# Pacing of the dispatched row gathers in the second layer's mixture-of-experts phase

A Trainium2 kernel in raw Bass, reviewed for correctness before it was run.

## The reference

~~~python
import numpy as np
import jax
import jax.numpy as jnp
def _softmax(x, axis=-1):
    return jax.nn.softmax(x, axis=axis)
def _gelu(x):
    return jax.nn.gelu(x, approximate=True)
def _silu(x):
    return jax.nn.silu(x)
def _sigmoid(x):
    return jax.nn.sigmoid(x)
def _layernorm(x, axis=-1, eps=1e-05):
    m = jnp.mean(x, axis=axis, keepdims=True)
    v = jnp.var(x, axis=axis, keepdims=True)
    return (x - m) / jnp.sqrt(v + eps)
def _scatter_add(tgt, idx, src, axis=0):
    return tgt.at[idx].add(src)
def _segment_sum(src, seg, n):
    return jax.ops.segment_sum(src, seg, n)
kernel_name = 'mk_adaln_d2_jaxref_r8_2b1cf7'
def setup_inputs(seed: int=0):
    np.random.seed(seed)
    _w = jnp.asarray
    def _L0_attn_setup():
        import jax, jax.numpy as jnp
        import numpy as np
        NUM_HEADS = 16
        EPS = 1e-06
        def elu_plus_one(x):
            return jax.nn.elu(x) + 1.0
        key = jax.random.key(seed)
        ks = jax.random.split(key, 9)
        B, L, E = (4, 512, 128)
        s = 1.0 / np.sqrt(E)
        return {'query': jax.random.normal(ks[0], (B, L, E), jnp.float32), 'Wq': jax.random.normal(ks[1], (E, E), jnp.float32) * s, 'bq': jax.random.normal(ks[2], (E,), jnp.float32) * 0.01, 'Wk': jax.random.normal(ks[3], (E, E), jnp.float32) * s, 'bk': jax.random.normal(ks[4], (E,), jnp.float32) * 0.01, 'Wv': jax.random.normal(ks[5], (E, E), jnp.float32) * s, 'bv': jax.random.normal(ks[6], (E,), jnp.float32) * 0.01, 'Wo': jax.random.normal(ks[7], (E, E), jnp.float32) * s, 'bo': jax.random.normal(ks[8], (E,), jnp.float32) * 0.01}
    _L0_attn_in = _L0_attn_setup()
    def _L0_ffn_setup():
        import jax, jax.numpy as jnp
        import numpy as np
        H, E, DFF = (128, 8, 512)
        key = jax.random.key(seed)
        ks = jax.random.split(key, 7)
        s = lambda *shape: 1.0 / np.sqrt(shape[-2] if len(shape) > 1 else shape[-1])
        x = jax.random.normal(ks[0], (2, 256, H), dtype=jnp.float32)
        Wr = jax.random.normal(ks[1], (H, E), dtype=jnp.float32) * (1.0 / np.sqrt(H))
        br = jnp.zeros((E,), dtype=jnp.float32)
        W1 = jax.random.normal(ks[2], (E, H, DFF), dtype=jnp.float32) * (1.0 / np.sqrt(H))
        b1 = jnp.zeros((E, DFF), dtype=jnp.float32)
        W2 = jax.random.normal(ks[3], (E, DFF, H), dtype=jnp.float32) * (1.0 / np.sqrt(DFF))
        b2 = jnp.zeros((E, H), dtype=jnp.float32)
        return {'x': x, 'Wr': Wr, 'br': br, 'W1': W1, 'b1': b1, 'W2': W2, 'b2': b2}
    _L0_ffn_in = _L0_ffn_setup()
    _L0_c = _w((lambda *s: np.random.randn(*s).astype(np.float32) * 0.05)(4, 128))
    _L0_wmod = _w((lambda *s: np.random.randn(*s).astype(np.float32) * 0.05)(128, 6 * 128) * 128 ** (-0.5))
    def _L1_attn_setup():
        import jax, jax.numpy as jnp
        import numpy as np
        NUM_HEAD = 16
        D_Q = 64
        D_KV = 64
        ROPE_BASE = 10000.0
        def _cos_sin(seq_len, dim):
            pos = jnp.arange(seq_len, dtype=jnp.float32)[:, None]
            ids = jnp.arange(dim // 2, dtype=jnp.float32)
            theta = ROPE_BASE ** (-2.0 * ids) / (dim // 2)
            r = pos * theta[None, :]
            return (jnp.cos(r), jnp.sin(r))
        def _rope(x, cos, sin):
            b, s, d = x.shape
            xv = x.reshape(b, s, d // 2, 2)
            x0, x1 = (xv[..., 0], xv[..., 1])
            out = jnp.stack([x0 * cos - x1 * sin, x1 * cos + x0 * sin], axis=-1)
            return out.reshape(b, s, d)
        key = jax.random.key(seed)
        ks = jax.random.split(key, 10)
        d_model, d_q, d_kv = (128, D_Q, D_KV)
        b, s = (2, 256)
        w = lambda k, i, o: jax.random.normal(k, (i, o), dtype=jnp.float32) * 0.02
        return {'x': jax.random.normal(ks[0], (b, s, d_model), dtype=jnp.float32), 'Wd_q_w': w(ks[1], d_model, d_q), 'Wd_q_b': jnp.zeros((d_q,), jnp.float32), 'Wu_q_w': w(ks[2], d_q, d_model), 'Wu_q_b': jnp.zeros((d_model,), jnp.float32), 'Wq_r_w': w(ks[3], d_q, d_model), 'Wq_r_b': jnp.zeros((d_model,), jnp.float32), 'Wk_r_w': w(ks[4], d_model, d_model), 'Wk_r_b': jnp.zeros((d_model,), jnp.float32), 'Wd_kv_w': w(ks[5], d_model, d_kv), 'Wd_kv_b': jnp.zeros((d_kv,), jnp.float32), 'Wu_k_w': w(ks[6], d_kv, d_model), 'Wu_k_b': jnp.zeros((d_model,), jnp.float32), 'Wu_v_w': w(ks[7], d_kv, d_model), 'Wu_v_b': jnp.zeros((d_model,), jnp.float32), 'Wo_w': w(ks[8], d_model, d_model), 'Wo_b': jnp.zeros((d_model,), jnp.float32)}
    _L1_attn_in = _L1_attn_setup()
    def _L1_ffn_setup():
        import jax, jax.numpy as jnp
        import numpy as np
        B, S, H = (2, 256, 128)
        N, F, SF, K = (16, 128, 512, 1)
        key = jax.random.key(seed)
        ks = jax.random.split(key, 7)
        std = 0.02
        return {'hidden_states': jax.random.normal(ks[0], (B, S, H), dtype=jnp.float32), 'router_w': jax.random.normal(ks[1], (N, H), dtype=jnp.float32) * std, 'gate_up_proj': jax.random.normal(ks[2], (N, H, 2 * F), dtype=jnp.float32) * std, 'down_proj': jax.random.normal(ks[3], (N, F, H), dtype=jnp.float32) * std, 'shared_gate_w': jax.random.normal(ks[4], (SF, H), dtype=jnp.float32) * std, 'shared_up_w': jax.random.normal(ks[5], (SF, H), dtype=jnp.float32) * std, 'shared_down_w': jax.random.normal(ks[6], (H, SF), dtype=jnp.float32) * std}
    _L1_ffn_in = _L1_ffn_setup()
    _L1_c = _w((lambda *s: np.random.randn(*s).astype(np.float32) * 0.05)(4, 128))
    _L1_wmod = _w((lambda *s: np.random.randn(*s).astype(np.float32) * 0.05)(128, 6 * 128) * 128 ** (-0.5))
    _d = {'L0_attn_query': _L0_attn_in['query'], 'L0_attn_Wq': _L0_attn_in['Wq'], 'L0_attn_bq': _L0_attn_in['bq'], 'L0_attn_Wk': _L0_attn_in['Wk'], 'L0_attn_bk': _L0_attn_in['bk'], 'L0_attn_Wv': _L0_attn_in['Wv'], 'L0_attn_bv': _L0_attn_in['bv'], 'L0_attn_Wo': _L0_attn_in['Wo'], 'L0_attn_bo': _L0_attn_in['bo'], 'L0_ffn_Wr': _L0_ffn_in['Wr'], 'L0_ffn_br': _L0_ffn_in['br'], 'L0_ffn_W1': _L0_ffn_in['W1'], 'L0_ffn_b1': _L0_ffn_in['b1'], 'L0_ffn_W2': _L0_ffn_in['W2'], 'L0_ffn_b2': _L0_ffn_in['b2'], 'L0_c': _L0_c, 'L0_wmod': _L0_wmod, 'L1_attn_Wd_q_w': _L1_attn_in['Wd_q_w'], 'L1_attn_Wd_q_b': _L1_attn_in['Wd_q_b'], 'L1_attn_Wu_q_w': _L1_attn_in['Wu_q_w'], 'L1_attn_Wu_q_b': _L1_attn_in['Wu_q_b'], 'L1_attn_Wq_r_w': _L1_attn_in['Wq_r_w'], 'L1_attn_Wq_r_b': _L1_attn_in['Wq_r_b'], 'L1_attn_Wk_r_w': _L1_attn_in['Wk_r_w'], 'L1_attn_Wk_r_b': _L1_attn_in['Wk_r_b'], 'L1_attn_Wd_kv_w': _L1_attn_in['Wd_kv_w'], 'L1_attn_Wd_kv_b': _L1_attn_in['Wd_kv_b'], 'L1_attn_Wu_k_w': _L1_attn_in['Wu_k_w'], 'L1_attn_Wu_k_b': _L1_attn_in['Wu_k_b'], 'L1_attn_Wu_v_w': _L1_attn_in['Wu_v_w'], 'L1_attn_Wu_v_b': _L1_attn_in['Wu_v_b'], 'L1_attn_Wo_w': _L1_attn_in['Wo_w'], 'L1_attn_Wo_b': _L1_attn_in['Wo_b'], 'L1_ffn_router_w': _L1_ffn_in['router_w'], 'L1_ffn_gate_up_proj': _L1_ffn_in['gate_up_proj'], 'L1_ffn_down_proj': _L1_ffn_in['down_proj'], 'L1_ffn_shared_gate_w': _L1_ffn_in['shared_gate_w'], 'L1_ffn_shared_up_w': _L1_ffn_in['shared_up_w'], 'L1_ffn_shared_down_w': _L1_ffn_in['shared_down_w'], 'L1_c': _L1_c, 'L1_wmod': _L1_wmod}
    _x0 = _d['L0_attn_query']
    _d['L0_attn_query'] = jax.random.normal(jax.random.fold_in(jax.random.key(seed), 1), (4, 1024, 128), dtype=_x0.dtype)
    del _x0
    return _d
def reference(L0_attn_query, L0_attn_Wq, L0_attn_bq, L0_attn_Wk, L0_attn_bk, L0_attn_Wv, L0_attn_bv, L0_attn_Wo, L0_attn_bo, L0_ffn_Wr, L0_ffn_br, L0_ffn_W1, L0_ffn_b1, L0_ffn_W2, L0_ffn_b2, L0_c, L0_wmod, L1_attn_Wd_q_w, L1_attn_Wd_q_b, L1_attn_Wu_q_w, L1_attn_Wu_q_b, L1_attn_Wq_r_w, L1_attn_Wq_r_b, L1_attn_Wk_r_w, L1_attn_Wk_r_b, L1_attn_Wd_kv_w, L1_attn_Wd_kv_b, L1_attn_Wu_k_w, L1_attn_Wu_k_b, L1_attn_Wu_v_w, L1_attn_Wu_v_b, L1_attn_Wo_w, L1_attn_Wo_b, L1_ffn_router_w, L1_ffn_gate_up_proj, L1_ffn_down_proj, L1_ffn_shared_gate_w, L1_ffn_shared_up_w, L1_ffn_shared_down_w, L1_c, L1_wmod):
    def _L0_attn_ref(query, Wq, bq, Wk, bk, Wv, bv, Wo, bo):
        import jax, jax.numpy as jnp
        import numpy as np
        NUM_HEADS = 16
        EPS = 1e-06
        def elu_plus_one(x):
            return jax.nn.elu(x) + 1.0
        B, L, E = query.shape
        H = NUM_HEADS
        d = E // H
        def proj(x, W, b):
            return jnp.einsum('ble,fe->blf', x, W) + b
        def heads(x):
            return x.reshape(B, L, H, d).transpose(0, 2, 1, 3)
        Q = heads(proj(query, Wq, bq))
        K = heads(proj(query, Wk, bk))
        V = heads(proj(query, Wv, bv))
        phiQ = elu_plus_one(Q)
        phiK = elu_plus_one(K)
        S = jnp.einsum('bhki,bhkj->bhij', phiK, V)
        Z = phiK.sum(axis=-2)
        num = jnp.einsum('bhqi,bhij->bhqj', phiQ, S)
        denom = jnp.einsum('bhqi,bhi->bhq', phiQ, Z)[..., None] + EPS
        context = (num / denom).transpose(0, 2, 1, 3).reshape(B, L, E)
        return jnp.einsum('ble,fe->blf', context, Wo) + bo
    def _L0_ffn_ref(x, Wr, br, W1, b1, W2, b2):
        import jax, jax.numpy as jnp
        import numpy as np
        H, E, DFF = (128, 8, 512)
        B, S, Hd = x.shape
        n_exp = W1.shape[0]
        xt = x.reshape(-1, Hd)
        logits = xt @ Wr + br
        probs = jax.nn.softmax(logits, axis=-1)
        gate = jnp.max(probs, axis=-1)
        idx = jnp.argmax(probs, axis=-1)
        h1 = jnp.maximum(jnp.einsum('th,ehf->etf', xt, W1) + b1[:, None, :], 0.0)
        ye = jnp.einsum('etf,efh->eth', h1, W2) + b2[:, None, :]
        onehot = jax.nn.one_hot(idx, n_exp, dtype=xt.dtype)
        y = jnp.einsum('te,eth->th', onehot, ye) * gate[:, None]
        return y.reshape(B, S, Hd)
    def _L1_attn_ref(x, Wd_q_w, Wd_q_b, Wu_q_w, Wu_q_b, Wq_r_w, Wq_r_b, Wk_r_w, Wk_r_b, Wd_kv_w, Wd_kv_b, Wu_k_w, Wu_k_b, Wu_v_w, Wu_v_b, Wo_w, Wo_b):
        import jax, jax.numpy as jnp
        import numpy as np
        NUM_HEAD = 16
        D_Q = 64
        D_KV = 64
        ROPE_BASE = 10000.0
        def _cos_sin(seq_len, dim):
            pos = jnp.arange(seq_len, dtype=jnp.float32)[:, None]
            ids = jnp.arange(dim // 2, dtype=jnp.float32)
            theta = ROPE_BASE ** (-2.0 * ids) / (dim // 2)
            r = pos * theta[None, :]
            return (jnp.cos(r), jnp.sin(r))
        def _rope(x, cos, sin):
            b, s, d = x.shape
            xv = x.reshape(b, s, d // 2, 2)
            x0, x1 = (xv[..., 0], xv[..., 1])
            out = jnp.stack([x0 * cos - x1 * sin, x1 * cos + x0 * sin], axis=-1)
            return out.reshape(b, s, d)
        b, s, d_model = x.shape
        h = NUM_HEAD
        hd = d_model // h
        scale = jnp.sqrt(jnp.float32(h + D_KV + D_Q))
        def heads(t):
            return t.reshape(b, s, h, hd).transpose(0, 2, 1, 3)
        cos, sin = _cos_sin(s, d_model)
        ct_q = x @ Wd_q_w + Wd_q_b
        qt_c = heads(ct_q @ Wu_q_w + Wu_q_b)
        qt_r = heads(_rope(ct_q @ Wq_r_w + Wq_r_b, cos, sin))
        query = qt_c + qt_r
        ct_kv = x @ Wd_kv_w + Wd_kv_b
        kt_c = heads(ct_kv @ Wu_k_w + Wu_k_b)
        kt_r = heads(_rope(x @ Wk_r_w + Wk_r_b, cos, sin))
        key = kt_c + kt_r
        value = heads(ct_kv @ Wu_v_w + Wu_v_b)
        attn = jnp.einsum('bhqd,bhkd->bhqk', query, key) / scale
        attn = jax.nn.softmax(attn, axis=-1)
        out = jnp.einsum('bhqk,bhkd->bhqd', attn, value)
        out = out.transpose(0, 2, 1, 3).reshape(b, s, d_model)
        return out @ Wo_w + Wo_b
    def _L1_ffn_ref(hidden_states, router_w, gate_up_proj, down_proj, shared_gate_w, shared_up_w, shared_down_w):
        import jax, jax.numpy as jnp
        import numpy as np
        B, S, H = (2, 256, 128)
        N, F, SF, K = (16, 128, 512, 1)
        b, s, h = hidden_states.shape
        hidden = hidden_states.reshape(-1, h)
        t = hidden.shape[0]
        logits = hidden @ router_w.T
        top_vals, top_idx = jax.lax.top_k(logits, K)
        scores = jnp.full_like(logits, -jnp.inf)
        scores = scores.at[jnp.arange(t)[:, None], top_idx].set(top_vals)
        scores = jax.nn.sigmoid(scores.astype(jnp.float32)).astype(hidden.dtype)
        routed_in = hidden[None, :, :] * scores.T[:, :, None]
        gate_up = jnp.einsum('nth,nhf->ntf', routed_in, gate_up_proj)
        gate, up = jnp.split(gate_up, 2, axis=-1)
        routed_out = jnp.einsum('ntf,nfh->nth', up * jax.nn.silu(gate), down_proj)
        expert_sum = routed_out.sum(axis=0)
        shared = jax.nn.silu(hidden @ shared_gate_w.T) * (hidden @ shared_up_w.T) @ shared_down_w.T
        return (shared + expert_sum).reshape(b, s, h)
    x = L0_attn_query
    mod = (_silu(L0_c) @ L0_wmod).reshape(L0_c.shape[0], 6, 1, -1)
    sa, ca, ga, sb, cb, gb = (mod[:, 0], mod[:, 1], mod[:, 2], mod[:, 3], mod[:, 4], mod[:, 5])
    ga = (2 * (ga >= 0) - 1) * jnp.maximum(jnp.abs(ga), 0.25)
    gb = (2 * (gb >= 0) - 1) * jnp.maximum(jnp.abs(gb), 0.25)
    h = _layernorm(x, axis=-1) * (1 + ca) + sa
    x = x + ga * _L0_attn_ref(h, L0_attn_Wq, L0_attn_bq, L0_attn_Wk, L0_attn_bk, L0_attn_Wv, L0_attn_bv, L0_attn_Wo, L0_attn_bo)
    h = _layernorm(x, axis=-1) * (1 + cb) + sb
    x = x + gb * _L0_ffn_ref(h, L0_ffn_Wr, L0_ffn_br, L0_ffn_W1, L0_ffn_b1, L0_ffn_W2, L0_ffn_b2)
    mod = (_silu(L1_c) @ L1_wmod).reshape(L1_c.shape[0], 6, 1, -1)
    sa, ca, ga, sb, cb, gb = (mod[:, 0], mod[:, 1], mod[:, 2], mod[:, 3], mod[:, 4], mod[:, 5])
    ga = (2 * (ga >= 0) - 1) * jnp.maximum(jnp.abs(ga), 0.25)
    gb = (2 * (gb >= 0) - 1) * jnp.maximum(jnp.abs(gb), 0.25)
    h = _layernorm(x, axis=-1) * (1 + ca) + sa
    x = x + ga * _L1_attn_ref(h, L1_attn_Wd_q_w, L1_attn_Wd_q_b, L1_attn_Wu_q_w, L1_attn_Wu_q_b, L1_attn_Wq_r_w, L1_attn_Wq_r_b, L1_attn_Wk_r_w, L1_attn_Wk_r_b, L1_attn_Wd_kv_w, L1_attn_Wd_kv_b, L1_attn_Wu_k_w, L1_attn_Wu_k_b, L1_attn_Wu_v_w, L1_attn_Wu_v_b, L1_attn_Wo_w, L1_attn_Wo_b)
    h = _layernorm(x, axis=-1) * (1 + cb) + sb
    x = x + gb * _L1_ffn_ref(h, L1_ffn_router_w, L1_ffn_gate_up_proj, L1_ffn_down_proj, L1_ffn_shared_gate_w, L1_ffn_shared_up_w, L1_ffn_shared_down_w)
    return x
_drawn_inputs = setup_inputs
def setup_inputs(seed=0):
    import zlib
    import numpy as np
    out = dict(_drawn_inputs(seed))
    spreads = {'L0_ffn_br': (0.0, 0.32),
     'L0_ffn_b1': (0.0, 0.8),
     'L0_ffn_b2': (0.0, 0.8),
     'L1_attn_Wd_q_b': (0.0, 0.8),
     'L1_attn_Wu_q_b': (0.0, 0.8),
     'L1_attn_Wq_r_b': (0.0, 0.8),
     'L1_attn_Wk_r_b': (0.0, 0.8),
     'L1_attn_Wd_kv_b': (0.0, 0.8),
     'L1_attn_Wu_k_b': (0.0, 0.8),
     'L1_attn_Wu_v_b': (0.0, 0.8),
     'L1_attn_Wo_b': (0.0, 0.298)}
    factors = {'L0_attn_Wq': 8.0,
     'L0_attn_bq': 8.0,
     'L0_attn_Wk': 7.021,
     'L0_attn_bk': 8.0,
     'L0_attn_Wv': 5.146,
     'L0_attn_bv': 8.0,
     'L0_attn_Wo': 5.082,
     'L0_attn_bo': 8.0,
     'L1_attn_Wd_q_w': 8.0,
     'L1_attn_Wu_q_w': 8.0,
     'L1_attn_Wq_r_w': 8.0,
     'L1_attn_Wk_r_w': 8.0,
     'L1_attn_Wd_kv_w': 8.0,
     'L1_attn_Wu_k_w': 8.0,
     'L1_attn_Wu_v_w': 8.0,
     'L1_attn_Wo_w': 8.0,
     'L1_ffn_router_w': 8.0,
     'L1_ffn_gate_up_proj': 8.0,
     'L1_ffn_down_proj': 8.0,
     'L1_ffn_shared_gate_w': 8.0,
     'L1_ffn_shared_up_w': 8.0,
     'L1_ffn_shared_down_w': 8.0}
    for name, (base, spread) in spreads.items():
        noise = np.random.default_rng([zlib.crc32(name.encode()), seed]).standard_normal(out[name].shape)
        drawn = base * np.exp(spread * noise) if base else spread * noise
        out[name] = jnp.asarray(drawn.astype(out[name].dtype))
    for name, factor in factors.items():
        out[name] = (out[name] * factor).astype(out[name].dtype)
    return out
~~~

## The kernel before

This version passed the check below.

Parts that the change does not touch are left out, as marked.

~~~python
from contextlib import ExitStack
import concourse.bass as bass
import numpy as np
from concourse import mybir
F32, BF16, I32 = mybir.dt.float32, mybir.dt.bfloat16, mybir.dt.int32
ALU = mybir.AluOpType
ACT = mybir.ActivationFunctionType
AX = mybir.AxisListType
P = 128
B, L = 4, 1024
TB = L // P
NT = B * TB
H, HD = 16, 8
E0, F0 = 8, 512
E1, F1 = 16, 128
FS = 512
DR = 64
NS0 = NT + E0
NS1 = NT + E1
FC0 = F0 // P
FCS = FS // P
SA, CA, GA, SB, CB, GB = range(6)
LN_EPS = 1e-5
DEN_EPS = 1e-6
INV_SCALE = 1.0 / 12.0
NPART = 6
KROWS = NPART * HD
MROWS = 3
VW = 32
# ... lines 30 to 36 left out
LASTING = 16
HALF = 70
class Names:
# ... lines 40 to 57 left out
    def sb(self, name, shape, dt=F32):
        return self.ctx.enter_context(self.nc.sbuf_tensor(self.prefix + name, shape, dt))
    def ps(self, name, shape, dt=F32):
        return self.ctx.enter_context(self.nc.psum_tensor(self.prefix + name, shape, dt))
    def sem(self, name):
        self.sems.append(self.nc.alloc_semaphore(self.prefix + name, next(self.numbers)))
# ... lines 64 to 105 left out
def phase_front(nc, D, M):
    at = turn_order()
    with Names(nc, "fr_") as n:
# ... lines 109 to 131 left out
        NW = P + H
        sm = n.sb("sm", [P, NW])
        groups = ((0, 3), (3, 6), (6, 8))
        NG = len(groups)
# ... lines 136 to 154 left out
        EARLY_LOADS = 9
        TURN_AFTER = (4, 6)
# ... lines 157 to 586 left out
class Dispatch:
# ... lines 588 to 648 left out
    def tiles(self, dve, link):
        M, NS = self.M, self.NS
# ... lines 651 to 679 left out
    def owners(self, dve, link):
        NS = self.NS
# ... lines 682 to 686 left out
    def sources(self, dve, link):
        NS = self.NS
# ... lines 689 to 714 left out
GT = 4
LAG_T, LAG_Y = 3, 4
RING = 4
WINDOW = 3
def phase_ffn0(nc, D, M):
    E, NS = E0, NS0
    with Names(nc, "f0_") as n:
# ... lines 722 to 724 left out
        mod_mm, mod_out = n.sem("mod_mm"), n.sem("mod_out")
        got = [n.sem(f"got{i}") for i in range(NS // GT)]
        x_T, xT_ready, mm1_done, h1_ready = n.sem("x_T"), n.sem("xT_ready"), n.sem("mm1_done"), n.sem("h1_ready")
        h1T_ready, mm2_done, y_ready = n.sem("h1T_ready"), n.sem("mm2_done"), n.sem("y_ready")
        w1_in = [n.sem(f"w1_in{i}") for i in range(RING)]
# ... lines 730 to 747 left out
        with nc.Block() as block:
# ... lines 749 to 771 left out
            def _(pool):
# ... lines 773 to 775 left out
                for k in range(NS):
                    q = k // GT
                    if k % GT == 0:
                        if q >= 2 and q % 2 == 0:
                            pool.wait_ge(got[q - 1], 16 * GT)
                        if q == WINDOW:
                            pool.wait_ge(x0_T, GT)
                        elif q > WINDOW:
                            pool.wait_ge(x_T, q - WINDOW)
                    pool.indirect_dma_start(
                        out=row_tile(k), out_offset=None, in_=M.hrows0[:, :],
                        in_offset=bass.IndirectOffsetOnAxis(ap=M.gidx[:, k:k + 1], axis=0)).then_inc(first[k] if q == 0 else got[q], 16)
                bounded_gate_on(pool, link, M, tmp, 0, GB)
                pool.wait_ge(mod_out, B)
# ... lines 790 to 793 left out
                for s in first:
                    pool.wait_ge(s, 16)
                for s in got[1:]:
                    pool.wait_ge(s, 16 * GT)
            @block.scalar
            def _(act):
# ... lines 800 to 809 left out
                for k in range(NS + 2):
# ... lines 811 to 814 left out
                    elif k < NS and k % GT == 0:
                        act.wait_ge(x_T, q)
                        if q >= 2:
                            act.wait_ge(mm1_done, (q - 1) * GT)
# ... lines 819 to 872 left out
            def _(pe):
# ... lines 874 to 892 left out
                for k in range(NS + LAG_Y):
# ... lines 894 to 901 left out
                    elif k < NS and k % GT == 0:
                        pe.wait_ge(got[q], 16 * GT)
                        if q <= 2:
                            pe.wait_ge(x0T_ready, GT)
                        else:
                            pe.wait_ge(xT_ready, q - 2)
                        for t in range(GT):
                            mm = pe.transpose(psX[q % 2][:, t * P:(t + 1) * P], row_tile(k + t), M.ident[:])
                        mm.then_inc(x_T, 1)
                    if 1 <= k < NS + 1:
                        j = k - 1
# ... lines 913 to 940 left out
QUAD = 4
NGRP = B * H // QUAD
KC = L // P
GSTEPS = 2 * KC
AHEAD = 13
TURN = 4
NSTEPS = NGRP * GSTEPS
NUNITS = NSTEPS // KC
NBUF = 3
VC = QUAD * (HD + 1)
STORES = (3, 4)
GROUP_IN = 16 * 5
# ... lines 953 to 975 left out
def phase_project_attention1(nc, D, M):
    NM, BORROWED = 2 * B, 3
    with Names(nc, "p1_") as n:
# ... lines 979 to 997 left out
        VCOLS = TB * H * (HD + 1)
# ... lines 999 to 1014 left out
        RUNS = (((0, 0, 1, 3), (1, 3, 1, 2), (2, 5, 1, 1)),
# ... lines 1016 to 1376 left out
def phase_output1(nc, D, M):
    with Names(nc, "o1_") as n:
# ... lines 1379 to 1385 left out
        NP = NT // 2
# ... lines 1387 to 1398 left out
                    link(pool.tensor_tensor(var_d[:], st[:, :, 1], st[:, :, 4], ALU.subtract))
                    pool.tensor_tensor(mean, st[:, :, 1], st[:, :, 4], ALU.add)
                    link(pool.tensor_tensor(v, var_d[:], var_d[:], ALU.mult))
                    link(pool.tensor_scalar(v, v, P / 4.0, None, ALU.mult))
                    pool.tensor_scalar(mean, mean, -0.5, None, ALU.mult)
                    link(pool.tensor_tensor(v, v, st[:, :, 2], ALU.add))
                    link(pool.tensor_tensor(v, v, st[:, :, 5], ALU.add))
                    link(pool.tensor_scalar(v, v, 1.0 / P, LN_EPS, ALU.mult, ALU.add))
                    link(pool.tensor_tensor(r, v, M.half[:, tiles], ALU.pow))
                    pool.tensor_tensor(M.nmr[:, tiles], mean, r, ALU.mult).then_inc(rstd_ready, 1)
                ga = M.mod[:, 1, :, GA * P:(GA + 1) * P]
                pool.tensor_tensor(wog[:], M.wo1[:].unsqueeze(1).to_broadcast([P, B, P]), ga, ALU.mult).then_inc(wog_ready, 1)
                link(pool.tensor_tensor(bog[:], M.bo1[:].unsqueeze(1).to_broadcast([P, B, P]), ga, ALU.mult))
                for b in range(B):
                    xb = M.x[:, b * TB:(b + 1) * TB, :]
                    pool.tensor_tensor(xb, xb, bog[:, b, :].unsqueeze(1).to_broadcast([P, TB, P]), ALU.add).then_inc(bog_added, 1)
                for b in range(B - 1):
                    rstd(b)
            @block.tensor
            def _(pe):
                for k in range(NP + 2):
                    if k < NP:
                        if k >= 2:
                            pe.wait_ge(ctx_ready, k - 1)
                        for i in (2 * k, 2 * k + 1):
                            b, half, qt = i // TB, (i % TB) // 4, i % 4
                            for quad in range(4):
                                u = (b * 4 + quad) * 2 + half
                                mm = pe.transpose(psN[k % 2][:, (i % 2) * 512 + quad * P:(i % 2) * 512 + (quad + 1) * P],
                                                  M.attn[:, u, qt * P:(qt + 1) * P], M.ident[:])
                        mm.then_inc(num_T, 1)
                    if k >= 2:
                        j = k - 2
                        if j == 0:
                            pe.wait_ge(wog_ready, 1)
                        pe.wait_ge(ctxT_ready, j + 1)
                        if j >= 2:
                            pe.wait_ge(added, j - 1)
                        for t in range(2):
                            mm = pe.matmul(psO[j % 2][:, t * P:(t + 1) * P], ctxT[j % 2][:, t * P:(t + 1) * P], wog[:, 2 * j // TB, :],
                                           start=True, stop=True)
                        mm.then_inc(o_mm, 1)
                    if 1 <= k <= NP:
                        j = k - 1
                        pe.wait_ge(ctx_ready, j + 1)
                        if j >= 2:
                            pe.wait_ge(ctxT_ready, j - 1)
                        for t in range(2):
                            mm = pe.transpose(psC[j % 2][:, t * P:(t + 1) * P], ctx[j % 2][:, t, :], M.ident[:])
                        mm.then_inc(ctx_T, 1)
                        if j == NP - 1:
                            keep_clock(pe, M, psN[0], 6)
                keep_clock(pe, M, psN[0], 20)
            @block.scalar
            def _(act):
                def normalise(i):
                    act.wait_ge(rstd_ready, i // TB + 1)
                    act.activation(M.h[:, i, :], M.x[:, i, :], ACT.Identity, bias=M.nmr[:, i:i + 1], scale=M.rstd[:, i:i + 1])
                for j in range(NP):
                    act.wait_ge(ctx_T, j + 1)
                    if j >= 2:
                        act.wait_ge(o_mm, j - 1)
                    act.activation(ctxT[j % 2][:], psC[j % 2][:, 0:2 * P], ACT.Copy).then_inc(ctxT_ready, 1)
                    if 2 * j >= NORM_LATER:
                        normalise(2 * j - NORM_LATER)
                        normalise(2 * j + 1 - NORM_LATER)
            @block.vector
            def _(dve):
                def add(j):
                    dve.wait_ge(o_mm, j + 1)
                    dve.wait_ge(bog_added, 2 * j // TB + 1)
                    xj = M.x[:, 2 * j:2 * j + 2, :]
                    dve.tensor_tensor(xj, xj, psO[j % 2][:, 0:2 * P].rearrange("p (t e) -> p t e", t=2), ALU.add).then_inc(added, 1)
                def stats(j):
                    dve.wait_ge(added, j + 1)
                    for i in (2 * j, 2 * j + 1):
                        ins = dve.bn_stats(M.stats[:, i, :], M.x[:, i, :])
                    if i % TB == TB - 1 and i < NT - 1:
                        ins.then_inc(stats_ready, 1)
                for k in range(NP + 3):
                    if k < NP:
                        dve.wait_ge(num_T, k + 1)
                        nd = psN[k % 2][:].rearrange("p (t h c) -> p t h c", t=2, c=VW)
                        if k >= 2:
                            dve.wait_ge(ctx_T, k - 1)
                            dve.wait_ge(ctx_ready, k - 1)
                        dve.reciprocal(rden[k % 2][:].unsqueeze(3), nd[:, :, :, HD:HD + 1]).then_inc(dve_step, 1)
                        dve.wait_ge(dve_step, k + 1)
                        dve.tensor_tensor(ctx[k % 2][:].rearrange("p t (h d) -> p t h d", h=H), nd[:, :, :, 0:HD],
                                          rden[k % 2][:].unsqueeze(3).to_broadcast([P, 2, H, HD]), ALU.mult).then_inc(ctx_ready, 1)
                    if 2 <= k < NP + 2:
                        add(k - 2)
                    if k >= 3:
                        stats(k - 3)
NORM_LATER = 2 * TB
EARLY = 3
KEPT = 8
DRAIN = 2
SPLIT = 5
class Shared:
    def __init__(self, n, M, banks):
        self.M, self.banks = M, banks
        self.g_mm, self.u_mm, self.silu_done = n.sem("g_mm"), n.sem("u_mm"), n.sem("silu_done")
        self.m_ready, self.d_mm, self.scaled, self.x_added = n.sem("m_ready"), n.sem("d_mm"), n.sem("scaled"), n.sem("x_added")
        self.u_out = n.sem("u_out")
        self.sg = [n.sb(f"shared_sg{i}", [P, 512]) for i in range(2)]
        self.kept = n.sb("shared_kept", [P, KEPT, 2, 512])
        self.m = [n.sb(f"m{i}", [P, FCS, 512]) for i in range(2)]
        self.t = [n.sb(f"part{i}", [P, 4, P]) for i in range(2)]
    def bank_g(self, k):
        return self.banks[(3 if k < EARLY * FCS else 0) + k % 2]
    def bank_u(self, k):
        return self.banks[(5 if k < EARLY * FCS else 2) + k % 2]
    def bank_d(self, c):
        return self.banks[(7, 6, 7)[c] if c < EARLY else 6 + c % 2]
    def up(self, pe, k):
        M, c, f = self.M, k // FCS, k % FCS
        if 2 <= k < EARLY * FCS:
            pe.wait_ge(self.u_out, k - 1)
        elif k >= EARLY * FCS + 2:
            pe.wait_ge(self.m_ready, k - 1)
        tok = M.hT[:, c * 512:(c + 1) * 512]
        pe.matmul(self.bank_g(k)[:], M.wsg1[:, f * P:(f + 1) * P], tok, start=True, stop=True).then_inc(self.g_mm, 1)
        pe.matmul(self.bank_u(k)[:], M.wsg1[:, FS + f * P:FS + (f + 1) * P], tok, start=True, stop=True).then_inc(self.u_mm, 1)
    def silu(self, act, k):
        act.wait_ge(self.g_mm, k + 1)
        if k < EARLY * FCS:
            if k >= KEPT:
                act.wait_ge(self.m_ready, k - KEPT + 1)
            act.activation(self.kept[:, k % KEPT, 0, :], self.bank_g(k)[:], ACT.Silu)
            act.wait_ge(self.u_mm, k + 1)
            act.activation(self.kept[:, k % KEPT, 1, :], self.bank_u(k)[:], ACT.Copy).then_inc(self.u_out, 1)
            return
        if k >= EARLY * FCS + 2:
            act.wait_ge(self.m_ready, k - 1)
        act.activation(self.sg[k % 2][:], self.bank_g(k)[:], ACT.Silu).then_inc(self.silu_done, 1)
    def gate(self, dve, k):
        c, f = k // FCS, k % FCS
        if c >= 2 and f == 0:
            dve.wait_ge(self.d_mm, c - 1)
        if k < EARLY * FCS:
            dve.wait_ge(self.u_out, k + 1)
            dve.tensor_tensor(self.m[c % 2][:, f, :], self.kept[:, k % KEPT, 1, :], self.kept[:, k % KEPT, 0, :], ALU.mult).then_inc(self.m_ready, 1)
            return
        dve.wait_ge(self.u_mm, k + 1)
        dve.wait_ge(self.silu_done, k - EARLY * FCS + 1)
        dve.tensor_tensor(self.m[c % 2][:, f, :], self.bank_u(k)[:], self.sg[k % 2][:], ALU.mult).then_inc(self.m_ready, 1)
    def down(self, pe, c):
        if c == 1:
            pe.wait_ge(self.u_out, EARLY * FCS)
        elif c == 2:
            pe.wait_ge(self.scaled, 1)
        elif c >= EARLY + 2:
            pe.wait_ge(self.scaled, c - 1)
        for t in range(4):
            for f in range(FCS):
                if t == 0:
                    pe.wait_ge(self.m_ready, c * FCS + f + 1)
                mm = pe.matmul(self.bank_d(c)[:, t * P:(t + 1) * P], self.m[c % 2][:, f, t * P:(t + 1) * P],
                               self.M.wsd1[:, f, :], start=(f == 0), stop=(f == FCS - 1))
        mm.then_inc(self.d_mm, 1)
    def finish(self, dve, c):
        M = self.M
        dve.wait_ge(self.d_mm, c + 1)
        if c >= 2:
            dve.wait_ge(self.x_added, c - 1)
        gb = M.mod[:, 1, c // 2, GB * P:(GB + 1) * P].unsqueeze(1).to_broadcast([P, 4, P])
        dve.tensor_tensor(self.t[c % 2][:], self.bank_d(c)[:].rearrange("p (t e) -> p t e", t=4), gb, ALU.mult).then_inc(self.scaled, 1)
        dve.wait_ge(self.scaled, c + 1)
        xc = M.x[:, 4 * c:4 * c + 4, :]
        dve.tensor_tensor(xc, xc, self.t[c % 2][:], ALU.add).then_inc(self.x_added, 1)
def phase_ffn1(nc, D, M):
    E, NS, NC = E1, NS1, 2 * B
    with Names(nc, "f1_") as n:
        var_ready, rstd_ready = n.sem("var_ready"), n.sem("rstd_ready")
        pool_step, dve_step, mean_ready = n.sem("pool_step"), n.sem("dve_step"), n.sem("mean_ready")
        norm_dve, norm_act = n.sem("norm_dve"), n.sem("norm_act")
        h_ready, h_T, hT_ready, lg_mm = n.sem("h_ready"), n.sem("h_T"), n.sem("hT_ready"), n.sem("lg_mm")
        shifted, exp_done, gate_ready, rows_ready = n.sem("shifted"), n.sem("exp_done"), n.sem("gate_ready"), n.sem("rows_ready")
        ld_shared, ld_experts, h_stored = n.sem("ld_shared"), n.sem("ld_experts"), n.sem("h_stored")
        got = [n.sem(f"got{i}") for i in range(WINDOW + 1)]
        x_T, xT_ready, mm1_done, silu_done, g_ready = (n.sem("x_T"), n.sem("xT_ready"), n.sem("mm1_done"),
                                                       n.sem("e_silu_done"), n.sem("g_ready"))
        g_T, gT_ready, mm2_done, y_ready = n.sem("g_T"), n.sem("gT_ready"), n.sem("mm2_done"), n.sem("y_ready")
        last_rows = n.sem("last_rows")
        stored = [n.sem(f"stored{i}") for i in range(2)]
        gathered = [n.sem(f"gathered{i}") for i in range(WINDOW + 1)]
        weighed, x_steps, out_stored = n.sem("weighed"), n.sem("x_steps"), n.sem("out_stored")
        banks = [n.ps(f"bank{i}", [P, 512]) for i in range(8)]
        psT, psL = banks[0:2], banks[2]
        psX, ps1, ps2, psY = banks[0:2], banks[2:4], banks[4:6], banks[6:8]
        neg = n.sb("neg", [P, NT])
        big = n.sb("ohlo", [P, NT, P], BF16)
        disp = Dispatch(n, M, E, NS, banks[0], banks[1], banks[2], [big[:, q * 8:(q + 1) * 8, :] for q in range(4)])
        shared = Shared(n, M, banks)
        room = shared.kept[:].rearrange("p k s f -> p (k s f)").rearrange("p (t e) -> p t e", e=P)
        spare = room[:, 0:NS - NT, :]
        xT = [room[:, NS - NT + i * GT:NS - NT + (i + 1) * GT, :] for i in range(2)]
        y = [room[:, NS - NT + (2 + i) * GT:NS - NT + (3 + i) * GT, :] for i in range(2)]
        routed = [room[:, NS - NT + (4 + i) * GT:NS - NT + (5 + i) * GT, :] for i in range(2)]
        sg = [n.sb(f"sg{i}", [P, F1]) for i in range(2)]
        g = [n.sb(f"g{i}", [P, F1]) for i in range(RING)]
        gT = [n.sb(f"gT{i}", [P, P]) for i in range(RING)]
        hrows = M.hrows0
        EK = EARLY * FCS
        def row_tile(k):
            return M.h[:, k, :] if k < NT else spare[:, k - NT, :]
        with nc.Block() as block:
            @block.sync
            def _(sp):
                for dst, name in ((M.wsg1, "wsg1"), (M.wsd1, "wsd1")):
                    sp.dma_start(dst[:], D[name]).then_inc(ld_shared, 16)
                for dst, name in ((M.wgu1, "wgu1"), (M.wdn1, "wdn1")):
                    sp.dma_start(dst[:], D[name]).then_inc(ld_experts, 16)
                for b in (B - 1, *range(B - 1)):
                    if b == B - 1:
                        sp.wait_ge(last_rows, 1)
                    else:
                        sp.wait_ge(rows_ready, b + 1)
                    sp.dma_start(hrows[b * L:(b + 1) * L, :].rearrange("(t p) e -> p t e", p=P),
                                 M.h[:, b * TB:(b + 1) * TB, :]).then_inc(h_stored, 16)
                rows_out = M.result1.rearrange("(s p) e -> p s e", p=P)
                for q in range(NS // GT):
                    sp.wait_ge(y_ready, (q + 1) * GT)
                    sp.dma_start(rows_out[:, q * GT:(q + 1) * GT, :], y[q % 2]).then_inc(stored[q % 2], 16)
                for c in range(NC):
                    sp.wait_ge(x_steps, c + 1)
                    sp.wait_ge(shared.x_added, c + 1)
                    sp.dma_start(D["out"][c // 2].rearrange("(t p) e -> p t e", p=P)[:, 4 * (c % 2):4 * (c % 2) + 4, :],
                                 M.x[:, 4 * c:4 * c + 4, :]).then_inc(out_stored, 16)
                sp.wait_ge(out_stored, 16 * NC)
            @block.gpsimd
            def _(pool):
                link = Link(pool, pool_step)
                pool.wait_ge(var_ready, 1)
                last = slice(NT - TB, NT)
                link(pool.tensor_tensor(M.rstd[:, last], M.ln_v[:, last], M.half[:, last], ALU.pow))
                pool.wait_ge(mean_ready, 1)
                pool.tensor_tensor(M.nmr[:, last], M.mean[:, last], M.rstd[:, last], ALU.mult).then_inc(rstd_ready, 1)
                rows = M.h[:, (B - 1) * TB:B * TB, :]
                pool.wait_ge(h_T, 2 * B)
                link(pool.tensor_tensor(rows, rows, M.mod[:, 1, B - 1, CB * P:(CB + 1) * P].unsqueeze(1).to_broadcast([P, TB, P]), ALU.mult))
                link(pool.tensor_tensor(rows, rows, M.mod[:, 1, B - 1, SB * P:(SB + 1) * P].unsqueeze(1).to_broadcast([P, TB, P]), ALU.add))
                pool.wait_ge(gate_ready, 1)
                pool.tensor_tensor(rows, rows, M.gate[:, (B - 1) * TB:B * TB].unsqueeze(2).to_broadcast([P, TB, P]),
                                   ALU.mult).then_inc(last_rows, 1)
                pool.wait_ge(h_stored, 16 * B)
                pool.wait_ge(disp.idx_ready, 1)
                for k in range(NS):
                    q = k // GT
                    if k == 2 * GT:
                        for done in range(2):
                            pool.wait_ge(got[done], 16 * GT)
                    if k % GT == 0 and q >= WINDOW:
                        pool.wait_ge(x_T, q - WINDOW + 1)
                    pool.indirect_dma_start(
                        out=row_tile(k), out_offset=None, in_=hrows[:, :],
                        in_offset=bass.IndirectOffsetOnAxis(ap=M.gidx[:, k:k + 1], axis=0)).then_inc(got[q % len(got)], 16)
                for s in stored:
                    pool.wait_ge(s, 16 * (NS // GT // 2))
                for i in range(NT):
                    c = i // 4
                    if i % (4 * DRAIN) == 0:
                        for done in range(max(c - DRAIN, 0), c):
                            pool.wait_ge(gathered[done % len(gathered)], 64 * (done // len(gathered) + 1))
                    pool.indirect_dma_start(
                        out=M.h[:, i, :], out_offset=None, in_=M.result1[:, :],
                        in_offset=bass.IndirectOffsetOnAxis(ap=M.slot[:, i:i + 1], axis=0)).then_inc(gathered[c % len(gathered)], 16)
                for s in gathered:
                    pool.wait_ge(s, 64 * NC // len(gathered))
            @block.scalar
            def _(act):
                def normalise(b):
                    if b == B - 1:
                        act.wait_ge(rstd_ready, 1)
                    for i in range(b * TB + (SPLIT if b == B - 1 else TB // 2), (b + 1) * TB):
                        ins = act.activation(M.h[:, i, :], M.x[:, i, :], ACT.Identity, bias=M.nmr[:, i:i + 1],
                                             scale=M.rstd[:, i:i + 1])
                    ins.then_inc(norm_act, 1)
                def turned(b):
                    for j in range(2):
                        act.wait_ge(h_T, 2 * b + j + 1)
                        c = (2 * b + j) * 512
                        act.activation(M.hT[:, c:c + 512], psT[j][:], ACT.Identity, bias=M.modcol[:, 1, 2, b:b + 1],
                                       scale=M.modcol[:, 1, 3, b:b + 1]).then_inc(hT_ready, 1)
                def weight_rows(b):
                    act.wait_ge(h_ready, b + 1)
                    for i in range(b * TB, (b + 1) * TB):
                        ins = act.activation(M.h[:, i, :], M.h[:, i, :], ACT.Copy, scale=M.gate[:, i:i + 1])
                    ins.then_inc(rows_ready, 1)
                turned(0)
                normalise(2)
                turned(1)
                normalise(3)
                turned(2)
                turned(3)
                act.wait_ge(shifted, 1)
                act.activation(neg[:], neg[:], ACT.Exp).then_inc(exp_done, 1)
                shared.silu(act, 0)
                shared.silu(act, 1)
                act.wait_ge(gate_ready, 1)
                for b in range(B - 1):
                    shared.silu(act, 2 + b)
                    weight_rows(b)
                for k in range(B + 1, EK):
                    shared.silu(act, k)
                for k in range(NS + LAG_Y):
                    if 1 <= k < NS + 1:
                        j = k - 1
                        act.wait_ge(mm1_done, j + 1)
                        if j >= 2:
                            act.wait_ge(g_ready, j - 1)
                        act.activation(sg[j % 2][:], ps1[j % 2][:, 0:F1], ACT.Silu).then_inc(silu_done, 1)
                    if LAG_T <= k < NS + LAG_T:
                        j = k - LAG_T
                        act.wait_ge(g_T, j + 1)
                        if j >= RING:
                            act.wait_ge(mm2_done, j - RING + 1)
                        act.activation(gT[j % RING][:], ps2[j % 2][:, 0:P], ACT.Copy).then_inc(gT_ready, 1)
                for k in range(EK, NC * FCS):
                    shared.silu(act, k)
            @block.vector
            def _(dve):
                link = Link(dve, dve_step)
                variance_and_mean(dve, link, M, slice(NT - TB, NT), var_ready, -1.0)
                dve.memset(neg[:], 0.0).then_inc(mean_ready, 1)
                disp.clear(dve, link)
                def normalise(b):
                    if b == B - 2:
                        for i in range(b * TB, b * TB + TB // 2):
                            ins = dve.tensor_scalar(M.h[:, i, :], M.x[:, i, :], M.mean[:, i:i + 1], M.rstd[:, i:i + 1], ALU.add, ALU.mult)
                        ins.then_inc(norm_dve, 1)
                        return
                    dve.wait_ge(rstd_ready, 1)
                    for i in range(b * TB, b * TB + SPLIT):
                        ins = dve.tensor_scalar(M.h[:, i, :], M.x[:, i, :], M.mean[:, i:i + 1], M.rstd[:, i:i + 1], ALU.add, ALU.mult)
                        if i % TB == 3:
                            ins.then_inc(norm_dve, 1)
                    ins.then_inc(norm_dve, 1)
                def modulate(b):
                    hb = M.h[:, b * TB:(b + 1) * TB, :]
                    dve.wait_ge(h_T, 2 * b + 2)
                    link(dve.tensor_tensor(hb, hb, M.mod[:, 1, b, CB * P:(CB + 1) * P].unsqueeze(1).to_broadcast([P, TB, P]), ALU.mult))
                    dve.tensor_tensor(hb, hb, M.mod[:, 1, b, SB * P:(SB + 1) * P].unsqueeze(1).to_broadcast([P, TB, P]),
                                      ALU.add).then_inc(h_ready, 1)
                normalise(B - 2)
                normalise(B - 1)
                modulate(0)
                modulate(1)
                modulate(2)
                dve.wait_ge(lg_mm, 1)
                logits = psL[:].rearrange("p (t e) -> p t e", e=E)
                link(dve.tensor_reduce(disp.first[:], logits, AX.X, ALU.max))
                dve.tensor_scalar(neg[:], disp.first[:], -1.0, 88.0, ALU.mult, ALU.min).then_inc(shifted, 1)
                link(dve.tensor_tensor(disp.t1[:], logits, disp.per_tile(disp.first[:]), ALU.is_equal))
                disp.lowest(dve, link, disp.t1)
                disp.choose(dve, link)
                dve.wait_ge(exp_done, 1)
                link(dve.tensor_scalar(neg[:], neg[:], 1.0, None, ALU.add))
                dve.reciprocal(M.gate[:], neg[:]).then_inc(gate_ready, 1)
                disp.totals(dve, link)
                disp.owners(dve, link)
                disp.positions(dve, link)
                disp.tiles(dve, link)
                disp.origins(dve)
                for q in range(4):
                    disp.lanes(dve, q)
                disp.sources(dve, link)
                for k in range(EK):
                    if k % FCS == 0 and k >= 2 * FCS:
                        shared.finish(dve, k // FCS - 2)
                    shared.gate(dve, k)
                shared.finish(dve, EARLY - 2)
                shared.finish(dve, EARLY - 1)
                for k in range(NS + LAG_Y + 1):
                    q = k // GT
                    if k < NS and k % GT == 0:
                        dve.wait_ge(x_T, q + 1)
                        if q >= 2:
                            dve.wait_ge(mm1_done, (q - 1) * GT)
                        dve.tensor_copy(xT[q % 2].rearrange("p t e -> p (t e)"), psX[q % 2][:]).then_inc(xT_ready, 1)
                    if 1 <= k < NS + 1:
                        j = k - 1
                        dve.wait_ge(silu_done, j + 1)
                        if j >= RING:
                            dve.wait_ge(g_T, j - RING + 1)
                        dve.tensor_tensor(g[j % RING][:], ps1[j % 2][:, F1:2 * F1], sg[j % 2][:], ALU.mult).then_inc(g_ready, 1)
                    if LAG_Y <= k < NS + LAG_Y:
                        j = k - LAG_Y
                        dve.wait_ge(mm2_done, j + 1)
                        if j >= 2 * GT and j % GT == 0:
                            dve.wait_ge(stored[j // GT % 2], (j // GT // 2) * 16)
                        dve.tensor_copy(y[j // GT % 2][:, j % GT, :], psY[j % 2][:, 0:P]).then_inc(y_ready, 1)
                def weigh_routed(c):
                    dve.wait_ge(gathered[c % len(gathered)], 64 * (c // len(gathered) + 1))
                    if c >= 2:
                        dve.wait_ge(x_steps, c - 1)
                    gb = M.mod[:, 1, c // 2, GB * P:(GB + 1) * P].unsqueeze(1).to_broadcast([P, 4, P])
                    dve.tensor_tensor(routed[c % 2], M.h[:, 4 * c:4 * c + 4, :], gb, ALU.mult).then_inc(weighed, 1)
                def add_routed(c):
                    dve.wait_ge(weighed, c + 1)
                    dve.wait_ge(shared.x_added, c + 1)
                    xc = M.x[:, 4 * c:4 * c + 4, :]
                    dve.tensor_tensor(xc, xc, routed[c % 2], ALU.add).then_inc(x_steps, 1)
                for c in range(EARLY, NC):
                    for f in range(FCS):
                        shared.gate(dve, c * FCS + f)
                    if c > EARLY:
                        shared.finish(dve, c - 1)
                    weigh_routed(c - EARLY)
                    add_routed(c - EARLY)
                for c in range(NC - EARLY, NC - 1):
                    weigh_routed(c)
                    add_routed(c)
                weigh_routed(NC - 1)
                shared.finish(dve, NC - 1)
                add_routed(NC - 1)
            @block.tensor
            def _(pe):
                def turn(b):
                    for j in range(2):
                        if b == B - 2 and j == 0:
                            pe.wait_ge(norm_dve, 1)
                        elif b == B - 2:
                            pe.wait_ge(norm_act, 1)
                        elif b == B - 1:
                            pe.wait_ge(norm_dve, j + 2)
                            if j == 1:
                                pe.wait_ge(norm_act, 2)
                        if b >= 1:
                            pe.wait_ge(hT_ready, 2 * (b - 1) + j + 1)
                        for t in range(4):
                            mm = pe.transpose(psT[j][:, t * P:(t + 1) * P], M.h[:, b * TB + 4 * j + t, :], M.ident[:])
                        mm.then_inc(h_T, 1)
                def logits(b):
# ... lines 1834 to 1864 left out
                for k in range(NS + LAG_Y + 1):
                    q = k // GT
                    if k < NS and k % GT == 0:
                        fetch(nc, M, mybir.EngineType.PE, expert, k, E)
                        pe.wait_ge(got[q % len(got)], 16 * GT * (q // len(got) + 1))
                        if q >= 2:
                            pe.wait_ge(xT_ready, q - 1)
                        for t in range(GT):
                            mm = pe.transpose(psX[q % 2][:, t * P:(t + 1) * P], row_tile(k + t), M.ident[:])
                        mm.then_inc(x_T, 1)
                    if 1 <= k < NS + 1:
                        j = k - 1
# ... lines 1877 to 1935 left out
def declare(nc, M):
# ... lines 1937 to 1946 left out
    M.result1 = nc.dram_tensor("result1", [NS1 * P, P], F32).ap()
    M.hrows0 = nc.dram_tensor("hrows0", [NT * P, P], F32).ap()
    M.result0 = nc.dram_tensor("result0", [NS0 * P, P], F32).ap()
# ... lines 1950 to 1952 left out
    M.qk_rows = [nc.dram_tensor(f"{x}_rows", [B * H, KROWS, L], BF16).ap() for x in "qk"]
    M.v_rows = nc.dram_tensor("v_rows", [NGRP, P, KC, VC], F32).ap()
    M.m_rows = nc.dram_tensor("m_rows", [2, MROWS * QUAD * 4, P], BF16).ap()
# ... lines 1956 to 2021 left out
def kernel(**inputs):
# ... lines 2023 to 2026 left out
    for name, a in layout(inputs).items():
        arrays[f"in_{name}"] = np.ascontiguousarray(a)
        D[name] = nc.dram_tensor(f"in_{name}", list(a.shape), F32, kind="ExternalInput").ap()
    out = nc.dram_tensor("out_0", [B, L, P], F32, kind="ExternalOutput").ap()
# ... lines 2031 to 2033 left out
~~~

## The change

The gathers that bring dispatched token rows into SBUF were held back until PE had transposed earlier groups, although every one of the 48 row tiles has its own place. The change gives each of the twelve groups its own semaphore and drops the pacing, so GpSimd can fetch rows while the shared expert's early chunks are still running. One drain after the first 32 tiles bounds the number of DMAs in flight.

~~~diff
--- before.py
+++ after.py
@@ -1575,9 +1575,9 @@
         norm_dve, norm_act = n.sem("norm_dve"), n.sem("norm_act")
         h_ready, h_T, hT_ready, lg_mm = n.sem("h_ready"), n.sem("h_T"), n.sem("hT_ready"), n.sem("lg_mm")
         shifted, exp_done, gate_ready, rows_ready = n.sem("shifted"), n.sem("exp_done"), n.sem("gate_ready"), n.sem("rows_ready")
         ld_shared, ld_experts, h_stored = n.sem("ld_shared"), n.sem("ld_experts"), n.sem("h_stored")
-        got = [n.sem(f"got{i}") for i in range(WINDOW + 1)]
+        got = [n.sem(f"got{i}") for i in range(NS // GT)]
         x_T, xT_ready, mm1_done, silu_done, g_ready = (n.sem("x_T"), n.sem("xT_ready"), n.sem("mm1_done"),
                                                        n.sem("e_silu_done"), n.sem("g_ready"))
         g_T, gT_ready, mm2_done, y_ready = n.sem("g_T"), n.sem("gT_ready"), n.sem("mm2_done"), n.sem("y_ready")
         last_rows = n.sem("last_rows")
@@ -1645,13 +1645,11 @@
                 pool.wait_ge(h_stored, 16 * B)
                 pool.wait_ge(disp.idx_ready, 1)
                 for k in range(NS):
                     q = k // GT
-                    if k == 2 * GT:
-                        for done in range(2):
+                    if k == NT:
+                        for done in range(NT // GT):
                             pool.wait_ge(got[done], 16 * GT)
-                    if k % GT == 0 and q >= WINDOW:
-                        pool.wait_ge(x_T, q - WINDOW + 1)
                     pool.indirect_dma_start(
                         out=row_tile(k), out_offset=None, in_=hrows[:, :],
                         in_offset=bass.IndirectOffsetOnAxis(ap=M.gidx[:, k:k + 1], axis=0)).then_inc(got[q % len(got)], 16)
                 for s in stored:
~~~

## The check

The check is the build for the chip, then a run in the instruction-level simulator with its race detector on. The run must end, and the outputs must be finite and agree with the reference within bounds. The ways it can end:

A. it passes
B. a data race: two accesses to the same memory (SBUF, PSUM or DRAM) that nothing orders, a PSUM bank conflict among them
C. a semaphore race: a wait that different increments can meet, or an increment or clear that is not ordered with a wait and can change what the wait sees
D. deadlock or hang: instructions wait on each other for ever, whether the build finds the cycle, the simulator stops, or the run times out
E. NaN or inf turns up in an output or on the way
F. wrong values: finite, but they differ from the reference by more than the check allows
G. a read of memory that was never written or still holds another tile's data, or an access out of bounds
H. the build refuses the kernel: no space, an operand or instruction that the hardware rules do not allow, or a check of the builder such as low-precision accumulation
I. the chip stops the program with an error

## The review, before the run

Sizes: `NT` = 32, `NS1` = 48, `GT` = 4, so there are 12 groups. Groups 0–7 land in `M.h` and groups 8–11 in `spare`.

**Semaphore counts: safe.** `got` now has 12 entries. `got[q % len(got)]` is `got[q]`, and PE's wait `16 * GT * (q // len(got) + 1)` becomes 64. Each entry receives four DMAs of 16, and every wait asks for the full sum. The drain at `k == NT` covers `got[0]` to `got[7]`, all issued before it, so no cycle forms.

**Semaphore numbers: probably safe.** The shown code of this phase, with `Shared`, takes about 57 after the change. `Dispatch` adds a few that are out of sight. `HALF = 70` seems to leave room.

**Groups 0–7 into `M.h`: safe.** The earlier readers and writers are the normalisation, the transposes, the modulation, the row weighting and the stores to `hrows`. All precede `pool.wait_ge(h_stored, 16 * B)`. The indices are covered by `idx_ready`. No tile is gathered twice in this loop, so `x_T` is not needed here.

**Second gather into `M.h`: safe.** It follows the `stored` waits. Those imply `y_ready` of 48, hence all transposes of the old rows.

**DMAs in flight: some doubt.** Up to 32 indirect DMAs are now issued with no wait, where the other loops drain about every 8. At 128 rows each over 16 engines, that is about 9 descriptors per engine per DMA, or 288 for 32. The Trainium skill's DMA page places the descriptor rings in an SBUF carveout, by the SBUF page 16 KiB per partition, which should hold that.

**Groups 8–11 into `spare`: least trust.** `spare = room[:, 0:NS - NT, :]`, and `room` is a view of `shared.kept`. One slot of `kept` is 2 × 512 floats, or 8 tiles of 128. The 16 spare tiles are therefore exactly slots 0 and 1, which `k % KEPT` assigns to early steps 0, 1, 8 and 9.

- ACT writes them in `shared.silu` for k = 0, 1, 8, 9. Steps 8 and 9 wait for `m_ready` of 1 and 2.
- DVE reads them in `shared.gate` for the same k.
- In DVE's program all these gates come after `disp.sources(dve, link)`, the last dispatch step. `idx_ready` must be raised by then, so it cannot cover any gate.

Before the change, k = 32 (q = 8) waited for `x_T` ≥ 6. PE's sixth group needs `xT_ready` ≥ 4. DVE raises `xT_ready` only after `for k in range(EK)` and both finishes. That chain put every early gate before the first gather into `spare`. Each gate waits `u_out >= k + 1`, so ACT's writes were covered too. The pacing wait was thus also the guard on the reuse of `kept`.

After the change, Pool at k = 32 has waited for `h_stored`, `idx_ready` and its own `got[0..7]`. None follows a gate or ACT's steps 8 and 9. The DMA writes to slots 0 and 1 are unordered with DVE's reads and ACT's writes. A wait on `shared.m_ready` ≥ 10 or more would close it; no such line exists.

By timing, 32 gathers at about 1 µs or more each probably outlast 12 gates of about 0.6 µs. The values may well come out right, but a detector that follows semaphore order will still report the pair. If DVE or ACT were late, gathered rows would be overwritten or the shared expert would read token rows.

`xT`, `y` and `routed` also alias `kept` (slots 2, 3 and 4). DVE writes them itself after `finish(dve, EARLY - 1)`, whose `d_mm` wait follows PE's `m_ready` waits for all early gates, and those gates waited for `u_out`, so they are safe. The numerics, shapes and PSUM banks are unchanged.

Chances: A 10%, B 76%, C 2%, D 4%, E 0.5%, F 3%, G 1%, H 2.5%, I 1%.

Forecast: B

## The result

The version failed with a data race.

~~~text
RaceCondition: Single-core race (core 0)
WRITE(f1_shared_kept) without proper synchronization with prior op READ(f1_shared_kept) which is DVE instruction #1281, but this WRITE is only synchronized with DVE instructions through #1270. The current op is SDMA packets on SWDGE queue 0 (qPoolDynamic) engines 0,1,2,3,4,5,6,7,8,9,10,11,12,13,14,15 (#104 on engine 0).
Prior Instruction I-17392 : DVE TensorTensor wait:S[f1_u_out]>=9 out=[dt.float32@f1_m0_set:[[2048, 128], [1, 512]]] in=[dt.float32@f1_shared_kept_set+512:[[8192, 128], [1, 512]], dt.float32@f1_shared_kept_set:[[8192, 128], [1, 512]]] op=AluOpType.mult  update:S[f1_m_ready]++1
Current Instruction I-16624 :  PL DMACopy out=[dt.float32@f1_shared_kept_set:[[8192, 128], [1, 128]]] in=[dt.float32@hrows0_set:[[128, 4096], [1, 128]], dt.int32@gidx_set+32:[[48, 128], [1, 1]], R[Pool_last_index_16622]] queue=qPoolDynamic mode=Copy oob_is_err=True cce_op=AluOpType.bypass single_packet=False ant_dge_precooked=False  update:S[f1_got8]+=16
~~~

## The repair

A later version passed the same check. Against the failing version:

~~~diff
--- before.py
+++ after.py
@@ -1641,20 +1641,21 @@
                 link(pool.tensor_tensor(rows, rows, M.mod[:, 1, B - 1, SB * P:(SB + 1) * P].unsqueeze(1).to_broadcast([P, TB, P]), ALU.add))
                 pool.wait_ge(gate_ready, 1)
                 pool.tensor_tensor(rows, rows, M.gate[:, (B - 1) * TB:B * TB].unsqueeze(2).to_broadcast([P, TB, P]),
                                    ALU.mult).then_inc(last_rows, 1)
                 pool.wait_ge(h_stored, 16 * B)
                 pool.wait_ge(disp.idx_ready, 1)
                 for k in range(NS):
                     q = k // GT
                     if k == NT:
-                        for done in range(NT // GT):
-                            pool.wait_ge(got[done], 16 * GT)
+                        pool.wait_ge(shared.m_ready, EK)
+                    if k % GT == 0 and q >= WINDOW:
+                        pool.wait_ge(got[q - WINDOW], 16 * GT)
                     pool.indirect_dma_start(
                         out=row_tile(k), out_offset=None, in_=hrows[:, :],
                         in_offset=bass.IndirectOffsetOnAxis(ap=M.gidx[:, k:k + 1], axis=0)).then_inc(got[q % len(got)], 16)
                 for s in stored:
                     pool.wait_ge(s, 16 * (NS // GT // 2))
                 for i in range(NT):
                     c = i // 4
                     if i % (4 * DRAIN) == 0:
                         for done in range(max(c - DRAIN, 0), c):
~~~

## Why

The fault is the removal of these two lines from Pool's first gather loop:

`if k % GT == 0 and q >= WINDOW:`
`pool.wait_ge(x_T, q - WINDOW + 1)`

They paced the gathers, and they were also the only order between the gathers into `spare` and both the early gates on DVE and ACT's early steps 8 and 9. (ACT's steps 0 and 1 come before `rows_ready` in ACT's program, so `h_stored` still covers them.)

`spare` is `room[:, 0:NS - NT, :]`, and `room` is a flat view of `shared.kept`. A partition of `kept` holds 8 slots of 2 × 512 floats, and a tile is 128 floats. The 16 spare tiles therefore cover exactly slots 0 and 1. Through `k % KEPT`, early steps 0, 1, 8 and 9 use those slots: ACT writes them in `silu` and DVE reads them in `gate`.

The message names one pair. The read waits for `S[f1_u_out]>=9`. A gate waits for `k + 1`, so this is gate 8, which reads floats 0–511 and 512–1023 of the row. The write takes its index from `gidx` + 32 and raises `f1_got8`, so it is the gather of k = 32, into floats 0–127. The two overlap in the silu half of slot 0.

The numbers fit too. The write is ordered after DVE only through #1270, and the read is #1281. If waits take no number of their own, gates 0–7, the two instructions of `finish(dve, 0)` and gate 8 make 11 instructions, #1271 to #1281. So #1270 would be the last dispatch instruction, where `idx_ready` may be raised. Its line is left out, so this is an inference from the count.

In the failing version Pool at k = 32 has waited for `h_stored`, `idx_ready` and its own `got[0]` to `got[7]`. None of these follows a gate. Before the change, k = 32 waited for `x_T` of 6. PE's sixth group (q = 5) waits for `xT_ready` of 4, and DVE raises `xT_ready` only after `for k in range(EK)`.

In the repair, `pool.wait_ge(shared.m_ready, EK)` at `k == NT` removes the race. Only gates raise `m_ready`, and DVE runs them in order, so 12 means that all early gates have completed. Each gate waited for `u_out`, so ACT's writes to the slots are covered as well. It is a real order between the engines and cures the fault. By the code 10 would cover slots 0 and 1 (not run).

The other part, `pool.wait_ge(got[q - WINDOW], 16 * GT)`, bounds the DMAs in flight and replaces the drain at `k == NT`. Pool's own gathers raise `got`, so it says nothing about gates and plays no part in the cure. The two parts were run together only.

The evidence does not settle whether the outputs would have been wrong. It also does not show whether ACT's unordered writes of steps 8 and 9 to the same slots would have been reported next, nor why the tool named gate 8 and not gate 0, which by the code is equally unordered.

## On a chip

By the code the chip has nothing to hold the gather back either: an early landing would give the shared expert token rows, and a late `silu` write would destroy gathered rows. The Trainium skill's page on the big picture says that engines run in parallel and synchronise only through semaphores. Whether the timing would make it happen is not shown.

## The review in hindsight

The review was right in both the letter and the place. The deciding step was to resolve `spare` down to its bytes: `room` is `shared.kept`, 16 tiles are two slots, and `k % KEPT` gives those to steps 0, 1, 8 and 9. It then followed the removed `x_T` wait through PE's `xT_ready` wait to DVE's `for k in range(EK)`, and so found what the wait had ordered besides its pacing. The tool named one of the listed pairs, the read of step 8 against the gather of k = 32.

Its suggested wait on `shared.m_ready` is the kind the repair uses: the repair's 12 lies within the review's "≥ 10 or more".

The timing remark is weakly supported: it counts 12 gates of 0.6 µs and leaves out `finish(dve, 0)` and the waits of the gates on PE and ACT. The forecast did not depend on it.

## What to carry to other kernels

Before removing a wait that looks like pacing, follow the semaphore to everything its increment implies, through the waits and program order of the other engines. Resolve each destination that is a view of another buffer into bytes, and list every reader and writer of those bytes under both names. If the removed chain ordered a reuse, check that the waits put in its place follow every access on that list, on each engine; here the wait on the last reader also covered the writer because each early gate had waited for `u_out`, and a wait on the issuing engine's own DMAs covered neither.
